# Four transformer layers with key-masked attention and MLP blocks

A Trainium2 kernel in raw Bass, and a series of changes to it. Each change is traced through the code, then its result is given.

Five engine blocks run side by side and are ordered only by semaphores: the sync queue loads weights and inputs, PE multiplies into PSUM, Activation and Vector move PSUM to SBUF and apply the functions, and Pool works on SBUF alone. Pool first fills constants such as `ident`, `ones`, `V0` and row 96 of `K0` and `Q0`, then raises `consts_ready`. The first attention runs `TILES * PAIRS`, that is 64, steps: `scores` multiplies `Q0` by `K0`, `exp0` writes `prob0`, Pool scales it, PE transposes it and multiplies it with `V0`. `K0` and `Q0` hold three 32-row blocks of split operands in rows 0 to 95, and row 96 adds the key mask. The later layers reuse the same pattern of counted waits, with `x` as the running activation and four results stored at the end.

## The inputs

The reference program's inputs, by name, type and shape:

~~~text
x: float32 [4, 256, 256]
ctx_2048: float32 [4, 64, 256]
mask_BxS2_ik0: int32 [4, 64]
mask_BxS2_bf1: bool [4, 64]
L0_xattn_q_w: float32 [256, 256]
L0_xattn_q_b: float32 [256]
L0_xattn_kv_w: float32 [256, 512]
L0_xattn_kv_b: float32 [512]
L0_xattn_out_w: float32 [256, 256]
L0_xattn_out_b: float32 [256]
L0_xattn_postnorm_w: float32 [256]
L0_xattn_mlp_w1: float32 [256, 1024]
L0_xattn_mlp_b1: float32 [1024]
L0_xattn_mlp_w2: float32 [1024, 256]
L0_xattn_mlp_b2: float32 [256]
L1_xattn_ln1_scale: float32 [256]
L1_xattn_ln1_offset: float32 [256]
L1_xattn_wq1: float32 [256, 2048]
L1_xattn_bq1: float32 [2048]
L1_xattn_wk1: float32 [256, 2048]
L1_xattn_bk1: float32 [2048]
L1_xattn_wv1: float32 [256, 2048]
L1_xattn_bv1: float32 [2048]
L1_xattn_wo1: float32 [2048, 256]
L1_xattn_bo1: float32 [256]
L1_xattn_bias_k1: float32 [1, 1, 16, 128]
L1_xattn_bias_v1: float32 [1, 1, 16, 128]
L1_xattn_ln2_scale: float32 [256]
L1_xattn_ln2_offset: float32 [256]
L1_xattn_wq2: float32 [256, 2048]
L1_xattn_bq2: float32 [2048]
L1_xattn_wk2: float32 [256, 2048]
L1_xattn_bk2: float32 [2048]
L1_xattn_wv2: float32 [256, 2048]
L1_xattn_bv2: float32 [2048]
L1_xattn_wo2: float32 [2048, 256]
L1_xattn_bo2: float32 [256]
L1_xattn_bias_k2: float32 [1, 1, 16, 128]
L1_xattn_bias_v2: float32 [1, 1, 16, 128]
L1_xattn_ln_mlp_scale: float32 [256]
L1_xattn_ln_mlp_offset: float32 [256]
L1_xattn_w_fc1: float32 [256, 1024]
L1_xattn_b_fc1: float32 [1024]
L1_xattn_w_fc2: float32 [1024, 256]
L1_xattn_b_fc2: float32 [256]
L2_xattn_ln1_w: float32 [256]
L2_xattn_ln1_b: float32 [256]
L2_xattn_q_w: float32 [256, 256]
L2_xattn_q_b: float32 [256]
L2_xattn_k_w: float32 [256, 256]
L2_xattn_k_b: float32 [256]
L2_xattn_v_w: float32 [256, 256]
L2_xattn_v_b: float32 [256]
L2_xattn_cproj_w: float32 [256, 256]
L2_xattn_cproj_b: float32 [256]
L2_xattn_ln2_w: float32 [256]
L2_xattn_ln2_b: float32 [256]
L2_xattn_fc_w: float32 [256, 1024]
L2_xattn_fc_b: float32 [1024]
L2_xattn_proj_w: float32 [1024, 256]
L2_xattn_proj_b: float32 [256]
L3_xattn_ln1_scale: float32 [256]
L3_xattn_ln1_offset: float32 [256]
L3_xattn_wq1: float32 [256, 2048]
L3_xattn_bq1: float32 [2048]
L3_xattn_wk1: float32 [256, 2048]
L3_xattn_bk1: float32 [2048]
L3_xattn_wv1: float32 [256, 2048]
L3_xattn_bv1: float32 [2048]
L3_xattn_wo1: float32 [2048, 256]
L3_xattn_bo1: float32 [256]
L3_xattn_bias_k1: float32 [1, 1, 16, 128]
L3_xattn_bias_v1: float32 [1, 1, 16, 128]
L3_xattn_ln2_scale: float32 [256]
L3_xattn_ln2_offset: float32 [256]
L3_xattn_wq2: float32 [256, 2048]
L3_xattn_bq2: float32 [2048]
L3_xattn_wk2: float32 [256, 2048]
L3_xattn_bk2: float32 [2048]
L3_xattn_wv2: float32 [256, 2048]
L3_xattn_bv2: float32 [2048]
L3_xattn_wo2: float32 [2048, 256]
L3_xattn_bo2: float32 [256]
L3_xattn_bias_k2: float32 [1, 1, 16, 128]
L3_xattn_bias_v2: float32 [1, 1, 16, 128]
L3_xattn_ln_mlp_scale: float32 [256]
L3_xattn_ln_mlp_offset: float32 [256]
L3_xattn_w_fc1: float32 [256, 1024]
L3_xattn_b_fc1: float32 [1024]
L3_xattn_w_fc2: float32 [1024, 256]
L3_xattn_b_fc2: float32 [256]
~~~

## The kernel

This version passes the check below. Parts that the changes do not touch are left out, as marked.

~~~python
import numpy as np
from contextlib import ExitStack
import concourse.bass as bass
from concourse import mybir
F32 = mybir.dt.float32
F32R = mybir.dt.float32r
I32 = mybir.dt.int32
U8 = mybir.dt.uint8
ACT = mybir.ActivationFunctionType
ALU = mybir.AluOpType
AX = mybir.AxisListType
P = 128
D = 256
DH = D // P
B = 4
S = 256
C = 64
TOK = B * S
TILES = TOK // P
H = 16
PAIRS = H // 2
HD = 16
HK = 128
F = 1024
FT = F // P
KEYS0 = S + C
VO = HD + 1
MASKED = -1.0e30
WIDTH = 4 * D + 1
RING = 4
WO = 3 * D + 1
VT0 = 5
ATTN = [("L1", 1), ("L1", 2), ("L3", 1), ("L3", 2)]
COLS = {}
def _col(name, n):
    COLS[name] = (sum(w for _, w in COLS.values()), n)
# ... lines 37 to 57 left out
NCOLS = sum(w for _, w in COLS.values())
ROWS = ["L0_out_b", "L0_mlp_b2", "L1_b_fc2", "L2_cproj_b", "L2_proj_b", "L3_b_fc2"]
UPDATES = [("L0", TILES), ("M0", B), ("T0", TILES), ("T1", TILES), ("M1", B),
           ("L2", TILES), ("M2", B), ("T2", TILES), ("T3", TILES), ("M3", B)]
def rows_before(phase):
    n = 0
    for name, k in UPDATES:
        if name == phase:
            return n
        n += k
    return n
# ... lines 69 to 75 left out
def build(nc, t):
    ctx = ExitStack()
    with ctx:
        def sb(name, shape, dt=F32):
            return ctx.enter_context(nc.sbuf_tensor(name, shape, dt))
        def sem(name):
            return ctx.enter_context(nc.semaphore(name))
# ... lines 83 to 95 left out
        def overlay(name, shape, dt):
            with nc.sbuf_tensor(name, shape, dt) as tile:
                return tile
        arena_r = overlay("arena_r", [P, 16384], F32R)
        arena = sb("arena", [P, 16384])
        A = arena[:, 0:8192].rearrange("p (d g r s k) -> p d g r s k", d=DH, g=2, r=PAIRS, s=4)
        VW = arena[:, 8192:16384].rearrange("p (b r n) -> p b r n", b=B, r=PAIRS)
# ... lines 103 to 110 left out
        HL = sb("HL", [P, DH, 2, KEYS0 + S], F32R)
        first_r = overlay("first_r", [P, 2 * 4 * KEYS0], F32R)
        K0 = first_r[:, :].rearrange("p (m j n) -> p m j n", m=2, j=4)
        PN = H * C + H
        prob = sb("prob", [P, 2, PN])
        wq = sb("wq", [P, 2, 2, D], F32R)
        VT = sb("VT", [P, 2, B * C])
        u = sb("u", [P, 2, D])
        vpart = sb("vpart", [P, 2, D])
        KC = arena[:, 9728:13824].rearrange("p (m b n) -> p m b n", m=4, b=B)
        VC = arena[:, 13824:14912].rearrange("p (b r e c) -> p b r e c", b=B, r=PAIRS, e=2)
# ... lines 122 to 140 left out
        KT = split_a[:, 0:4 * B * C].rearrange("p (k c n) -> p k c n", k=2, c=2)
# ... lines 142 to 165 left out
        ps = ctx.enter_context(nc.psum_tensor("ps", [P, 8, 512], F32))
        spare_k = nc.dram_tensor("spare_k", (B, 2, 2, P, KEYS0), F32).ap()
        spare_q = nc.dram_tensor("spare_q", (B, 2, 2, P, S), F32).ap()
        in_vec = sem("in_vec")
        in_vw0 = sem("in_vw0")
        in_kin = sem("in_kin")
        in_w0 = sem("in_w0")
        in_base = sem("in_base")
        in_w1 = sem("in_w1")
# ... lines 175 to 178 left out
        stored = sem("stored")
        pool_set = sem("pool_set")
        consts_ready = sem("consts_ready")
        mask_ready = sem("mask_ready")
        kvd_ready = sem("kvd_ready")
        xb_ready = sem("xb_ready")
        proj_ps = sem("proj_ps")
        proj_act = sem("proj_act")
        proj_dve = sem("proj_dve")
        s0_ps = sem("s0_ps")
        nb_ready = sem("nb_ready")
        p0_ready = sem("p0_ready")
        hl_out = [sem(f"hl_out{i}") for i in range(2)]
        in_k0 = [sem(f"in_k0_{i}") for i in range(2)]
        in_q0 = [sem(f"in_q0_{i}") for i in range(2)]
        q0_set = sem("q0_set")
        w0_scaled = sem("w0_scaled")
        base_ps = sem("base_ps")
        base_copied = sem("base_copied")
        hl_ready = sem("hl_ready")
        v0_ps = sem("v0_ps")
        v0_ready = sem("v0_ready")
        pv0_ps = sem("pv0_ps")
        o0_ready = sem("o0_ready")
        rinv0_ready = sem("rinv0_ready")
        w0_pool = sem("w0_pool")
        t0_ps = sem("t0_ps")
        pt0_ready = sem("pt0_ready")
        kv_ps = sem("kv_ps")
# ... lines 208 to 260 left out
        def col(name, i=0, n=1):
            at = COLS[name][0] + i
            return cols[:, at:at + n]
        PASSES = ((0, 0), (0, 1), (1, 0))
        HALF = H // 2 * C
# ... lines 266 to 271 left out
        TURN_M = ((7, 7), (5, 5), (4, 2), (5, 5))
        def turn_bank(l, b):
            return TURN_M[l][b] if b < 2 else 4
        JOBS = [("kc", m) for m in range(4)] + [("vc", b) for b in range(B)]
        NJ = len(JOBS)
        def step0(n):
            quad, s = n // 4, n % 4
            return quad // 4, 2 * (quad % 4) + s % 2, s // 2
        def base0_out(t):
            bank = 7 - t if t < 4 else 7
            return ps[:, bank, 0:S] if t % 2 else ps[:, bank, 0:KEYS0]
        def v0_out(b, j):
            if j < 2:
                return ps[:, 7 if b else 3, 256 * j:256 * j + 256]
            return ps[:, 7 if b else 2, 0:P]
        block = ctx.enter_context(nc.Block())
        SEQ = (0, 1, 3, 4)
        @block.sync
        def _(sp):
            sp.dma_start(w0, t["w0"]).then_inc(in_base, 16)
            sp.dma_start(kinT[:, :, 0, :], t["kinT"][:, :, 0, :]).then_inc(in_base, 16)
            sp.dma_start(cols[:, :], t["cols"]).then_inc(in_vec, 16)
            sp.dma_start(mask_i[:, :], t["mask_i"]).then_inc(in_vec, 16)
            sp.dma_start(mask_u[:, :], t["mask_u"]).then_inc(in_vec, 16)
            sp.dma_start(bo[:, :, :], t["bo"]).then_inc(in_vec, 16)
            sp.dma_start(arena[:, 10752:11264].rearrange("p (d n) -> p d n", d=DH), t["vw0"]).then_inc(in_vw0, 16)
            sp.dma_start(kinT[:, :, 1:B, :], t["kinT"][:, :, 1:B, :]).then_inc(in_kin, 16)
            sp.dma_start(ctxT[:, :, :, :], t["ctxT"]).then_inc(in_w0, 16)
            sp.dma_start(ow0, t["ow0"]).then_inc(in_w0, 16)
            sp.dma_start(x[:, :, :], t["x"]).then_inc(in_w0, 16)
            sp.dma_start(brow[:, :, :], t["brow"]).then_inc(in_w0, 16)
            def load_mlp(l):
                if l > 0:
                    sp.wait_ge(rows_done, rows_before(f"M{l - 1}") + B)
                sp.dma_start(w1[:, :, :], t["w1"][l]).then_inc(in_w1, 16)
                sp.dma_start(w2[:, :, :], t["w2"][l]).then_inc(in_w2, 16)
            def load_keys(a):
                if a >= 2:
                    sp.wait_ge(wq_ready, (a - 1) * H)
                sp.dma_start(lnb[:, a % 2, :, 0:D], t["lnb"][a]).then_inc(in_ln, 16)
                for h in range(H):
                    n = a * H + h
                    if n >= RING:
                        sp.wait_ge(vw_ps, n - RING + 1)
                        sp.wait_ge(vpart_ready, n - RING + 1)
                    sp.dma_start(ring[:, n % RING, :], t["heads"][a, h]).then_inc(in_ring[n % RING], 16)
            def spread0(b, m):
                q = 2 * b + m
                for w, (spare, at) in enumerate(((spare_k, slice(0, KEYS0)), (spare_q, slice(KEYS0, KEYS0 + S)))):
                    sp.wait_ge(hl_ready, 2 * q + w + 1)
                    sp.dma_start(spare[b, m].rearrange("c p n -> p c n"), HL[:, m, :, at].bitcast(F32))\
                        .then_inc(hl_out[w], 16)
                if b >= 1:
                    sp.wait_ge(s0_ps, 16 * (b - 1) + 8 * m + 8)
                if q == 0:
                    sp.wait_ge(mask_ready, 1)
                    sp.wait_ge(consts_ready, 1)
                sp.dma_start(K0[96:97, m, :, 0:C].bitcast(F32),
                             mask0[96:97, b * C:(b + 1) * C].bitcast(F32).unsqueeze(1).broadcast_to([1, 4, C]))\
                    .then_inc(in_k0[m], 16)
                sp.wait_ge(hl_out[0], 16 * (q + 1))
                for block, part in enumerate((0, 1, 0)):
                    sp.dma_start(K0[32 * block:32 * block + 32, m, :, :].bitcast(F32),
                                 spare_k[b, m, part].rearrange("(j q) n -> q j n", j=4)).then_inc(in_k0[m], 16)
                sp.wait_ge(hl_out[1], 16 * (q + 1))
                if q == 0:
                    sp.wait_ge(q0_set, 1)
                for block, part in enumerate((0, 0, 1)):
                    for e in range(2):
                        at = 32 * block + 16 * e
                        sp.dma_start(Q0[at:at + 16, m, :, e, :].bitcast(F32),
                                     spare_q[b, m, part].rearrange("(j e q) n -> e q j n", j=4, e=2)[e])\
                            .then_inc(in_q0[m], 16)
            spread0(0, 0)
            spread0(0, 1)
            load_mlp(0)
            for b in range(1, B):
                spread0(b, 0)
                spread0(b, 1)
            sp.wait_ge(s0_ps, TILES * PAIRS)
            load_keys(0)
            load_mlp(1)
            load_keys(1)
            sp.wait_ge(vw_ps, 2 * H)
            sp.wait_ge(vpart_ready, 2 * H)
            sp.dma_start(wp2, t["wp2"]).then_inc(in_l2, 16)
            sp.dma_start(vw2, t["vw2"]).then_inc(in_l2, 16)
            sp.wait_ge(rows_done, rows_before("M1"))
            sp.dma_start(ctxD, t["ctxD"]).then_inc(in_l2, 16)
            load_mlp(2)
            sp.wait_ge(rows_done, rows_before("M2"))
            load_keys(2)
            load_mlp(3)
            load_keys(3)
            for b in range(B):
                sp.wait_ge(rows_done, rows_before("M3") + b + 1)
                sp.dma_start(t["out"][b], x[:, 2 * b:2 * b + 2, :]).then_inc(stored, 16)
            sp.wait_ge(stored, 16 * B)
        @block.gpsimd
        def _(pool):
            g = nc.gpsimd
            g.memset(K0[96:97, :, :, :].bitcast(F32), 0.0).then_inc(pool_set, 1)
            g.memset(Q0[96:97, :, :, :, :].bitcast(F32), 1.0).then_inc(pool_set, 1)
            pool.wait_ge(pool_set, 2)
            g.memset(ident[:, :], 0.0).then_inc(pool_set, 1)
            g.memset(ones[:, :], 1.0).then_inc(pool_set, 1)
            g.memset(e16q[:, :], 0.0).then_inc(pool_set, 1)
            g.memset(V0, 0.0).then_inc(pool_set, 1)
            pool.wait_ge(pool_set, 6)
            g.affine_select(out=ident[:, :], in_=ident[:, :], compare_op=ALU.not_equal, fill=1.0,
                            base=0, pattern=[[-1, P]], channel_multiplier=1).then_inc(pool_set, 1)
            g.memset(e16q[:, :].rearrange("p (q r) -> p q r", q=4)[:, :, HD:HD + 1], 1.0).then_inc(pool_set, 1)
            g.memset(lnb[:, :, 1, D:D + 1], 1.0).then_inc(pool_set, 1)
            pool.wait_ge(pool_set, 9)
            g.memset(neg_half[:, :], -0.5).then_inc(consts_ready, 1)
            pool.wait_ge(consts_ready, 1)
            def add_row(dst, n, name):
                g.tensor_tensor(dst[:, n, :], x[:, n, :], brow[:, ROWS.index(name), :], ALU.add).then_inc(xb_ready, 1)
            pool.wait_ge(in_vec, 64)
            def keys(a, heads):
                scale, shift = lnb[:, a % 2, 0, 0:D], lnb[:, a % 2, 1, 0:D]
                for h in heads:
                    n = a * H + h
                    k = n % 2
                    if h == 0:
                        pool.wait_ge(in_ln, 16 * (a + 1))
                        g.tensor_tensor(shift, shift, scale, ALU.subtract).then_inc(g_ready, 1)
                    pool.wait_ge(in_ring[n % RING], 16 * (n // RING + 1))
                    if n >= 2:
                        pool.wait_ge(wq_ready, n - 1)
                    g.tensor_tensor(u[:, k, :], ring[:, n % RING, 512:768], scale, ALU.mult).then_inc(u_ready, 1)
                    pool.wait_ge(vpart_ready, n + 1)
                    if h == 0:
                        if a > 0:
                            pool.wait_ge(crow_ps, a)
                        g.tensor_copy(vacc[:, :], vpart[:, k, :]).then_inc(vacc_ready, 1)
                    else:
                        pool.wait_ge(vacc_ready, n)
                        g.tensor_tensor(vacc[:, :], vacc[:, :], vpart[:, k, :], ALU.add).then_inc(vacc_ready, 1)
            def split_weights(l, j):
                c, high = j // 2, j % 2 == 0
                part = slice(c % 2 * 512, c % 2 * 512 + 512)
                two = slice(2 * (c - 4), 2 * (c - 4) + 2)
                w = w1[:, c // 2, part] if c < 4 else w2[:, two, :]
                wH = w1H[:, c // 2, part] if c < 4 else w2H[:, two, :]
                wL = w1L[:, c // 2, part] if c < 4 else w2L[:, two, :]
                if j == 0:
                    pool.wait_ge(in_w1, 16 * (l + 1))
                if j == 8:
                    pool.wait_ge(in_w2, 16 * (l + 1))
                if high:
                    g.tensor_copy(wH, w).then_inc(w_step, 1)
                else:
                    pool.wait_ge(w_step, 8 * l + c + 1)
                    g.tensor_tensor(wL, w, wH.bitcast(F32), ALU.subtract).then_inc(w_split, 1)
            def power(phase, i, width):
                n, k = norms_before(phase) + i, i % 2
                pool.wait_ge(var_ready, n + 1)
                g.tensor_tensor(rstd[:, k, 0:width], var[:, k, 0:width], neg_half[:, 0:width], ALU.pow)\
                    .then_inc(rstd_ready, 1)
            pool.wait_ge(in_w0, 16 * 4)
            for n in range(TILES * PAIRS):
                pool.wait_ge(rinv0_ready, n + 1)
                w = prob0[:, n % 4, :].rearrange("p (e c) -> p e c", e=2)
                g.tensor_tensor(w, w, rinv[:, n % 2, 0:2].unsqueeze(2).broadcast_to([P, 2, KEYS0]), ALU.mult)\
                    .then_inc(w0_pool, 1)
                if n < TILES:
                    add_row(x0, n, "L0_out_b")
                if 24 <= n < 56 and n % 2 == 0:
                    split_weights(0, (n - 24) // 2)
                if n in (53, 55):
                    power("M0", (n - 53) // 2, 2)
            def first_norms(a):
                power(f"T{a}", 0, 1)
                power(f"T{a}", 1, 1)
            def tokens(a):
                for n in range(TILES):
                    k = n % 2
                    if n + 2 < TILES:
                        power(f"T{a}", n + 2, 1)
                    if n == 0:
                        pool.wait_ge(crow_ready, a + 1)
                    pool.wait_ge(z_ready, SEQ[a] * TILES + n + 1)
                    g.tensor_tensor(x[:, n, :], x[:, n, :], crow[:, :], ALU.add).then_inc(xb_ready, 1)
                    pool.wait_ge(rinv_ready, 8 * a + n + 1)
                    pm = prob[:, k, 0:HALF].rearrange("p (h c) -> p h c", c=C)
                    g.tensor_tensor(pm, pm, rinv[:, k, 0:H // 2].unsqueeze(2).broadcast_to([P, H // 2, C]), ALU.mult)\
                        .then_inc(p_ready, 1)
                    if a % 2 == 1:
                        split_weights(a, 2 * n)
                        split_weights(a, 2 * n + 1)
                    if a % 2 == 1 and n >= TILES - 3 and n < TILES - 1:
                        power(f"M{a}", n - (TILES - 3), 2)
            def mlp_rows(l, name):
                for b in range(B):
                    if b + 2 < B:
                        power(f"M{l}", b + 2, 2)
                    for n in (2 * b, 2 * b + 1):
                        if l > 0:
                            pool.wait_ge(zm_ready, l * B + b + 1)
                        add_row(x, n, name)
                    for pair in range(FT // 2):
                        two = slice(2 * pair, 2 * pair + 2)
                        pool.wait_ge(hid_ready, (l * B + b) * FT + 2 * pair + 2)
                        g.tensor_tensor(hidL[:, (b + 1) % 2, two, :], hid[:, (b + 1) % 2, two, :], hidH[:, b % 2, two, :].bitcast(F32),
                                        ALU.subtract).then_inc(hidL_ready, 1)
                    if l == 1 and b == 1:
                        pool.wait_ge(rows_done, rows_before("M1"))
                        g.memset(arena[:, 9728:14912], 0.0).then_inc(kc_step, 1)
                        pool.wait_ge(kc_step, 1)
                        g.memset(VC[0:C, :, :, 0, HD:VO], 1.0).then_inc(kc_clear, 1)
                        pool.wait_ge(kc_clear, 1)
                        g.memset(VC[C:P, :, :, 1, HD:VO], 1.0).then_inc(kc_clear, 1)
                        pool.wait_ge(kc_clear, 2)
            pool.wait_ge(xb_ready, TILES)
            mlp_rows(0, "L0_mlp_b2")
            keys(0, range(2))
# ... lines 489 to 498 left out
            for n in range(TILES):
                if n + 2 < TILES:
                    power("L2", n + 2, 1)
                pool.wait_ge(z_ready, 2 * TILES + n + 1)
                add_row(x, n, "L2_cproj_b")
                if n >= 4:
# ... lines 505 to 519 left out
        def _(pe):
            mm = nc.tensor.matmul
            def project():
                for n, (kind, i) in enumerate(JOBS):
# ... lines 524 to 526 left out
                    if kind == "kc":
                        for d in range(DH):
                            mm(o[:, 0:B * C], wp2[:, d, 512 + i * P:512 + (i + 1) * P], ctxT[:, 0, d, :],
                               start=(d == 0), stop=False)
                        mm(o[:, 0:B * C], e16q[:, :], mask2[:, :], start=False, stop=True).then_inc(proj_ps, 1)
                    else:
                        for d in range(DH):
# ... lines 534 to 580 left out
            def attend0():
                N = TILES * PAIRS
                def base(t):
# ... lines 584 to 586 left out
                    for d in range(DH):
                        last = mm(base0_out(t), w0[:, w, d, m * P:(m + 1) * P], kinT[:, d, b, C * w:KEYS0],
                                  start=(d == 0), stop=(d == 1))
                    last.then_inc(base_ps, 1)
                def values_of(b, j):
                    o = v0_out(b, j)
                    if j < 2:
                        for v in range(2):
                            for d in range(DH):
                                at = C * j + v * P
                                last = mm(o[:, v * P:(v + 1) * P], kinT[:, d, b, at:at + P], vw0[:, d, :, j, :],
                                          start=(d == 0), stop=(d == 1))
                    else:
                        for d in range(DH):
                            mm(o[0:C, 0:P], kinT[:, d, b, S:KEYS0], vw0[:, d, :, 0, :], start=(d == 0), stop=(d == 1))
                            last = mm(o[C:P, 0:P], kinT[:, d, b, 0:C], vw0[:, d, :, 1, :], start=(d == 0), stop=(d == 1))
                    last.then_inc(v0_ps, 1)
                def scores(n):
                    b, r, u = step0(n)
                    m, j = r // 4, r % 4
                    if n % 8 == 0:
                        pe.wait_ge(in_k0[m], 64 * (b + 1))
                        pe.wait_ge(in_q0[m], 96 * (b + 1))
                    if n == 1:
                        pe.wait_ge(v0_ready, 3)
                    if n >= 2:
                        pe.wait_ge(p0_ready, n - 1)
                    for e in range(2):
                        last = mm(ps[:, 2 * (n % 2) + e, 0:KEYS0], Q0[0:97, m, j, e, u * P:(u + 1) * P],
                                  K0[0:97, m, j, :], start=True, stop=True)
                    last.then_inc(s0_ps, 1)
                def turn(n):
                    pe.wait_ge(w0_pool, n + 1)
                    if n == 0:
                        pe.wait_ge(hl_ready, 4)
                    else:
                        pe.wait_ge(pt0_ready, n)
                    for c in range(VT0):
                        last = nc.tensor.transpose(ps[:, 4 + c // 4, (c % 4) * P:(c % 4 + 1) * P],
                                                   prob0[:, n % 4, c * P:(c + 1) * P], ident[:, :])
                    last.then_inc(t0_ps, 1)
                def values(n):
                    pe.wait_ge(pt0_ready, n + 2)
                    if n % 16 == 0:
                        pe.wait_ge(v0_ready, 3 * (n // 16) + 3)
                    if n % 8 == 0 and n > 0:
                        pe.wait_ge(o0_ready, n // 8)
                    for c in range(VT0):
                        for i in (n, n + 1):
                            b, r, u = step0(i)
                            at = slice(32 * (r % 4), 32 * (r % 4) + 32)
                            last = mm(ps[at, 6, u * P:(u + 1) * P], V0[:, b, c, r, :], pT0[:, i % 4, c, :],
                                      start=(c == 0), stop=(c == VT0 - 1))
                    last.then_inc(pv0_ps, 1)
                def output(g):
                    if g == 0:
                        pe.wait_ge(in_w0, 16 * 4)
                    pe.wait_ge(o0_ready, 2 * (g // 2 + 1))
                    bank = 6 if g == TILES - 2 else 7
# ... lines 646 to 649 left out
                def aside(step, b):
                    more = b + 1 < B
                    t = 4 * (b + 1)
                    if step == 0 and more:
                        pe.wait_ge(in_kin, 16)
                        pe.wait_ge(v0_ready, 3 * b + 3)
                        base(t)
# ... lines 657 to 685 left out
                for j in range(3):
                    values_of(0, j)
                pe.wait_ge(consts_ready, 1)
                for i in range(N + 4):
                    if i < N:
# ... lines 691 to 730 left out
            def keys(a, seq):
                l, i = ATTN[a]
                def products(h):
                    n = a * H + h
                    k = n % 2
                    pe.wait_ge(k_rest, n + 1)
                    pe.wait_ge(wq_ready, n + 1)
                    if n >= 2:
                        pe.wait_ge(a_act, n - 1)
                    for d in range(DH):
                        for p, (c, e) in enumerate(PASSES):
                            last = mm(ps[:, 2 + k, d * B * C:(d + 1) * B * C], wq[:, k, c, d * P:(d + 1) * P], KT[:, k, e, :],
                                      start=(p == 0), stop=(p == 2))
                    last.then_inc(a_ps, 1)
                    pe.wait_ge(v_ready, n + 1)
                    if h == 0:
                        pe.wait_ge(rows_done, rows_before(f"T{a}"))
                    if n >= 2:
                        pe.wait_ge(vw_act, n - 1)
                        pe.wait_ge(vw_dve, n - 1)
                    for g in range(2):
                        last = mm(ps[:, 4 + k, g * D:(g + 1) * D], VT[:, k, g * P:(g + 1) * P],
                                  ring[:, n % RING, WO:WO + D], start=True, stop=True)
                    last.then_inc(vw_ps, 1)
                for h in range(H):
                    if h >= 1 and h + 1 < H:
                        heads_kv(a, h + 1)
                    products(h)
                    if h == 0:
                        turn_z(0, seq * TILES, bank=6)
            def tokens(a, seq):
                base = seq * TILES
                pe.wait_ge(a_act, H * (a + 1))
                def constant_row():
# ... lines 765 to 767 left out
                    mm(ps[:, 6, 0:D], ones[:, :], vacc[:, :], start=True, stop=False)
                    mm(ps[:, 6, 0:D], ones[0:1, :], bo[:, a, :], start=False, stop=True).then_inc(crow_ps, 1)
                def scores(g):
                    n, k, b = base + g, g % 2, g // 2
                    pe.wait_ge(h_ready, n + 1)
                    if g >= 1:
                        pe.wait_ge(s_used, n)
                    sl = slice(2 * (b % 2), 2 * (b % 2) + 2)
                    for half in range(2):
                        cols_of = slice(4 * half, 4 * half + 4)
                        for d in range(DH):
                            last = mm(ps[:, half, :], hT[:, k, d, 0:P],
                                      A[:, d, b // 2, cols_of, sl, :].rearrange("p r s k -> p r (s k)"),
                                      start=(d == 0), stop=(d == 1))
                        last.then_inc(s_half if half == 0 else s_ps, 1)
# ... lines 783 to 845 left out
                def scores(g):
                    k, b = g % 2, g // 2
                    pe.wait_ge(q_ready, g + 1)
                    for m in range(4):
                        last = mm(ps[:, m, 0:4 * C], qT2[:, k, m, :], KC[:, m, b, :], start=True, stop=True)
                    last.then_inc(s_ps, 1)
# ... lines 852 to 867 left out
                def output(g):
                    pe.wait_ge(oT_ready, g + 1)
                    for d in range(DH):
                        last = mm(ps[:, 3, 256:512], oT[:, g % 2, d, :], vw2[:, 1, d, :], start=(d == 0), stop=(d == 1))
                    last.then_inc(o_ps, 1)
# ... lines 873 to 958 left out
                                cols[at, c:c + 1])
                return last
            ov = o[:, 0:D].rearrange("p (r e c) -> p r e c", r=PAIRS, e=2)
            copy(VC[0:C, i, :, 0, 0:HD], ov[0:C, :, 0, :], None)
            return copy(VC[C:P, i, :, 1, 0:HD], ov[C:P, :, 1, :], None)
        @block.scalar
        def _(act):
            a_ = nc.scalar.activation
            def copy(out, in_, bias):
                if bias is None:
                    return a_(out, in_, ACT.Copy)
                return a_(out, in_, ACT.Identity, bias=bias)
            act.wait_ge(in_vec, 64)
            def base0(t):
                m, w = t // 2 % 2, t % 2
                b, at = t // 4, slice(KEYS0, KEYS0 + S) if w else slice(0, KEYS0)
                act.wait_ge(base_ps, t + 1)
                if b >= 1:
                    act.wait_ge(hl_out[w], 16 * (2 * (b - 1) + m + 1))
                if t == 1:
                    act.wait_ge(w0_scaled, 2)
                a_(HL[:, m, 0, at], base0_out(t), ACT.Identity,
                   bias=qb0[:, m:m + 1] if w else col("L0_k_b", m)).then_inc(base_copied, 1)
            def values_of0(b, j):
                act.wait_ge(v0_ps, 3 * b + max(j, 1) + 1)
                o = v0_out(b, j)
                if j < 2:
                    last = a_(V0[:, b, 3 * j:3 * j + 2, :, HD * j:HD * j + HD],
                              o.rearrange("p (t r c) -> p t r c", t=2, r=PAIRS), ACT.Copy)
                else:
                    a_(V0[0:C, b, 2, :, 0:HD], o[0:C, 0:P].rearrange("p (r c) -> p r c", r=PAIRS), ACT.Copy)
                    last = a_(V0[C:P, b, 2, :, HD:2 * HD], o[C:P, 0:P].rearrange("p (r c) -> p r c", r=PAIRS), ACT.Copy)
                last.then_inc(v0_ready, 1)
            def exp0(n):
                act.wait_ge(nb_ready, n + 1)
                if n >= 2:
                    act.wait_ge(rinv0_ready, n - 1)
                if n >= 4:
                    act.wait_ge(t0_ps, n - 3)
                for e in range(2):
                    last = a_(prob0[:, n % 4, e * KEYS0:(e + 1) * KEYS0], ps[:, 2 * (n % 2) + e, 0:KEYS0], ACT.Exp,
                              bias=nb[:, n % 2, e:e + 1], scale=-1.0, accum_out=sm[:, n % 2, e:e + 1])
                last.then_inc(p0_ready, 1)
            def values0(half):
                b, d = half // 2, half % 2
                act.wait_ge(pv0_ps, 4 * (half + 1))
                if b >= 2 and d == 0:
                    act.wait_ge(o_ps, 2 * (b - 1))
                a_(oT0[:, b % 2, :, d, :], ps[:, 6, 0:2 * P].rearrange("p (u n) -> p u n", u=2), ACT.Identity,
                   bias=col("L0_v_b", d)).then_inc(o0_ready, 1)
            def turned_o(n, bias, at):
                k = n % 2
                act.wait_ge(oT_ps, n + 1)
                for d in range(DH):
                    last = a_(oT[:, k, d, :], ps[:, 7, at + d * P:at + (d + 1) * P], ACT.Identity, bias=col(bias, d))
                last.then_inc(oT_ready, 1)
            MLP = (("L0_postnorm_w", "zero", "L0_mlp_b1", ACT.Gelu_apprx_tanh),
# ... lines 1016 to 1018 left out
            def turned_m(l, b):
# ... lines 1020 to 1022 left out
                for dst in (hT, hH):
                    for d in range(DH):
                        last = a_(dst[:, k, d, :], ps[:, turn_bank(l, b), d * 256:(d + 1) * 256], ACT.Identity,
                                  scale=col(scale, d), bias=col(offset, d))
                last.then_inc(hm_ready, 1)
            def gelus(l, b, fs):
                n = l * B + b
                _, _, bias, gelu = MLP[l]
                for f in fs:
                    if f % 2 == 0:
                        act.wait_ge(f1_ps, n * FT + f + 2)
                    a_(hidH[:, b % 2, f, :], up_slot(l, b, f), gelu, bias=col(bias, f))
                    a_(hid[:, (b + 1) % 2, f, :], up_slot(l, b, f), gelu, bias=col(bias, f)).then_inc(hid_ready, 1)
                    if f == FT // 2 - 1 and 1 <= b < B - 1:
                        turned_m(l, b + 1)
            N = TILES * PAIRS
            for t in range(4):
                base0(t)
            act.wait_ge(consts_ready, 1)
            for j in range(3):
                values_of0(0, j)
            for i in range(N + 4):
                step, b = i % 16, i // 16
                if i < N:
                    exp0(i)
                if b + 1 < B:
                    if step in (0, 2, 8, 10):
                        base0(4 * (b + 1) + (0, 2, 8, 10).index(step))
                    elif step == 12:
                        values_of0(b + 1, 0)
                        values_of0(b + 1, 1)
                    elif step == 14:
                        values_of0(b + 1, 2)
                if i == N - 1:
                    turned_m(0, 0)
                elif i == N + 1:
                    gelus(0, 0, range(0, 4))
                    turned_m(0, 1)
                elif i == N + 2:
                    gelus(0, 0, range(4, FT))
                if i >= 11 and i % 8 == 3:
                    values0(i // 8 - 1)
            def plus_one(n, bank=7):
                act.wait_ge(zT_ps, n + 1)
                a_(hT[:, n % 2, :, 0:P], ps[:, bank, 0:D].rearrange("p (d n) -> p d n", d=DH), ACT.Identity,
                   bias=ones[:, 0:1]).then_inc(h_ready, 1)
            def scaled(n, scale, offset, bank=7):
                k = n % 2
# ... lines 1071 to 1075 left out
            def mlp(l):
                for b in range(1, B):
                    if b >= 2:
                        act.wait_ge(f2_ps, l * B + b - 1)
                    gelus(l, b, range(FT))
            def keys(a, seq):
                l, i = ATTN[a]
                if a == 0:
                    act.wait_ge(kvd_ready, 1)
                for step in range(H + 1):
                    n = a * H + step
                    k = n % 2
                    if step < H:
                        act.wait_ge(kv_ps, n + 1)
                        if n >= 2:
                            act.wait_ge(a_ps, n - 1)
                        a_(KT[:, k, 0, :], ps[:, k, 0:B * C], ACT.Identity, bias=kvd[:, 0, n:n + 1]).then_inc(k_ready, 1)
                        if n >= 2:
                            act.wait_ge(vw_ps, n - 1)
                        a_(VT[:, k, :], ps[:, k, 256:512], ACT.Identity, bias=kvd[:, 1, n:n + 1]).then_inc(v_ready, 1)
                        if n >= 2:
                            act.wait_ge(vacc_ready, n - 1)
                        a_(vpart[:, k, :], ring[:, n % RING, WO:WO + D], ACT.Copy, scale=col(f"{l}_bias_v{i}", step))\
                            .then_inc(vpart_ready, 1)
                    if step >= 1:
                        n, h = n - 1, step - 1
                        k = n % 2
                        act.wait_ge(a_ps, n + 1)
                        slots = slice(0, 4, 3) if h % 2 == 0 else slice(1, 3)
                        a_(A[:, :, :, h // 2, slots, :].rearrange("p d g s k -> p (d g) s k"),
                           ps[:, 2 + k, :].rearrange("p (dg s k) -> p dg s k", dg=4, s=2), ACT.Copy).then_inc(a_act, 1)
                        act.wait_ge(vw_ps, n + 1)
                        a_(VW[C:P, 1 - h % 2:B:2, h // 2, :], ps[C:P, 4 + k, :].rearrange("p (g n) -> p g n", g=2),
                           ACT.Copy).then_inc(vw_act, 1)
                    if step == 1:
                        plus_one(seq * TILES, bank=6)
            def tokens(a, seq):
# ... lines 1113 to 1121 left out
                for g in range(TILES):
                    n, k = base + g, g % 2
                    act.wait_ge(sub_half, 8 * a + g + 1)
                    a_(prob[:, k, 0:HALF], prob[:, k, 0:HALF], ACT.Exp, scale=scale).then_inc(e_half, 1)
                    if g >= 1:
                        turned_p(g - 1)
                    act.wait_ge(s_used, n + 1)
                    a_(prob[:, k, H * C:PN], mx2[:, k, :], ACT.Exp, scale=-scale)
                    a_(prob[:, k, HALF:H * C], prob[:, k, HALF:H * C], ACT.Exp, scale=scale).then_inc(e_ready, 1)
                    if g + 1 < TILES:
                        plus_one(base + g + 1)
# ... lines 1133 to 1188 left out
        def _(dve):
            v = nc.vector
            steps = [0]
            def link(ins):
                steps[0] += 1
                ins.then_inc(dve_step, 1)
                dve.wait_ge(dve_step, steps[0])
            def copy(out, in_, bias):
                if bias is None:
                    return v.tensor_copy(out, in_)
                return v.tensor_scalar(out, in_, bias, None, ALU.add)
            v.memset(Q0[0:96, :, :, :, :].bitcast(F32), 0.0).then_inc(q0_set, 1)
            dve.wait_ge(in_base, 32)
            v.tensor_scalar(w0[:, 1, :, :], w0[:, 1, :, :], -1.0 / HD, None, ALU.mult).then_inc(w0_scaled, 1)
# ... lines 1203 to 1209 left out
            link(v.tensor_copy(mask2[:, :], mask_u[:, :]))
            v.tensor_scalar(mask2[:, :], mask2[:, :], 0.0, MASKED, ALU.is_equal, ALU.mult).then_inc(mask_ready, 1)
            def split0(t):
                m, w = t // 2 % 2, t % 2
# ... lines 1214 to 1220 left out
            def max0(n):
# ... lines 1222 to 1224 left out
                j = 2 * (n % 2)
                v.tensor_reduce(nb[:, n % 2, :], ps[:, j:j + 2, 0:KEYS0], AX.X, ALU.min).then_inc(nb_ready, 1)
            def copy0(n):
                dve.wait_ge(t0_ps, n + 1)
# ... lines 1229 to 1238 left out
            def rows0(g):
                dve.wait_ge(o_ps, g + 1)
                dve.wait_ge(xb_ready, g + 1)
                bank = 6 if g == TILES - 2 else 7
                v.tensor_tensor(x0[:, g, :], ps[:, bank, 256:512], x0[:, g, :], ALU.add).then_inc(rows_done, 1)
            def spread(src, k, u, rms):
                if rms:
# ... lines 1246 to 1250 left out
            def normalise(dst, src, k, u, rms):
                if rms:
                    return v.tensor_scalar(dst, src, rstd[:, k, u:u + 1], None, ALU.mult)
                return v.tensor_scalar(dst, src, mv[:, k, u, 0:1], rstd[:, k, u:u + 1], ALU.subtract, ALU.mult)
            def mlp_spread(l, b):
                src, rms = (x0, True) if l == 0 else (x, False)
                for u in range(2):
                    last = spread(src[:, 2 * b + u, :], b % 2, u, rms)
                last.then_inc(var_ready, 1)
# ... lines 1260 to 1270 left out
            def mlp_split(l, b):
                dve.wait_ge(hm_ready, l * B + b + 1)
                v.tensor_tensor(hL[:, b % 2, :, :], hT[:, b % 2, :, :], hH[:, b % 2, :, :].bitcast(F32), ALU.subtract)\
                    .then_inc(hs_ready, 1)
            N = TILES * PAIRS
# ... lines 1276 to 1312 left out
            def keys_rest(a, h):
                n = a * H + h
                dve.wait_ge(v_ready, n + 1)
                v.scalar_tensor_tensor(KT[:, n % 2, 1, :], ps[:, n % 2, 0:B * C], kvd[:, 0, n:n + 1],
                                       KT[:, n % 2, 0, :].bitcast(F32), ALU.add, ALU.subtract).then_inc(k_rest, 1)
            def mlp(l):
                base = l * B
                def add(b):
                    dve.wait_ge(f2_ps, base + b + 1)
                    dve.wait_ge(xb_ready, TILES * XB_AT[f"M{l}"] + 2 * b + 2)
                    v.tensor_tensor(x[:, 2 * b:2 * b + 2, :], ps[:, 5:7, 0:D], x[:, 2 * b:2 * b + 2, :], ALU.add)\
                        .then_inc(rows_done, 1)
# ... lines 1325 to 1349 left out
            def keys(a, seq):
                dve.wait_ge(rows_done, rows_before(f"T{a}"))
                tile_spread(0)
                tile_spread(1)
                tile_z(f"T{a}", seq * TILES, 0)
                for h in range(H):
                    n = a * H + h
                    k, par = n % 2, h % 2
                    if h + 1 < H:
                        weights(a, h + 1)
                        keys_rest(a, h + 1)
                    dve.wait_ge(vw_ps, n + 1)
                    v.tensor_copy(VW[0:C, par:B:2, h // 2, :], ps[0:C, 4 + k, :].rearrange("p (g n) -> p g n", g=2))\
                        .then_inc(vw_dve, 1)
            def tile_spread(g):
                spread(x[:, g, :], g % 2, 0, False).then_inc(var_ready, 1)
# ... lines 1366 to 1379 left out
                    def of(stats, half):
                        return stats[:, k, part[half]].unsqueeze(2).broadcast_to([P, H // 2, C])
# ... lines 1382 to 1403 left out
                def add(g):
                    dve.wait_ge(o_ps, TILES + base + g + 1)
                    dve.wait_ge(xb_ready, TILES * XB_AT[f"T{a}"] + g + 1)
                    v.tensor_tensor(x[:, g, :], ps[:, 6, 0:D], x[:, g, :], ALU.add).then_inc(rows_done, 1)
# ... lines 1408 to 1432 left out
            def attend2(seq):
# ... lines 1434 to 1439 left out
                def queries(g):
                    dve.wait_ge(q_ps, g + 1)
                    v.tensor_tensor(qT2[:, g % 2, :, :], ps[:, 4, :].rearrange("p (m n) -> p m n", m=4),
                                    col("L2_q_b", 0, 4).unsqueeze(2).broadcast_to([P, 4, P]), ALU.add)\
                        .then_inc(q_ready, 1)
                def values(g):
# ... lines 1446 to 1450 left out
                    v.tensor_tensor(on[:, k, :].rearrange("p (q h c) -> p q h c", q=2, h=PAIRS), o[:, :, :, 0:HD],
                                    rk.unsqueeze(3).broadcast_to([P, 2, PAIRS, HD]), ALU.mult).then_inc(on_ready, 1)
                tile_z("L2", base + 2, 2)
                queries(0)
# ... lines 1455 to 1489 left out
            XB_AT = {"M0": 1, "T0": 2, "T1": 3, "M1": 4, "L2": 5, "M2": 6, "T2": 7, "T3": 8, "M3": 9}
# ... lines 1491 to 1505 left out
def _halves(w):
    return np.ascontiguousarray(np.asarray(w).reshape(-1, P, w.shape[-1]).transpose(1, 0, 2))
def _padded(w):
    out = np.zeros((w.shape[0], H, 32), w.dtype)
    out[:, :, :HD] = w.reshape(w.shape[0], H, HD)
    return out.reshape(w.shape[0], H * 32)
def _padded_bias(v, row16):
    out = np.zeros((H, 32), v.dtype)
    out[:, :HD] = v.reshape(H, HD)
    out[:, HD] = row16
    return out.reshape(4, P).T
# ... lines 1517 to 1570 left out
def kernel(**inputs):
# ... lines 1572 to 1575 left out
    for name, a in _layout(inputs).items():
        a = np.ascontiguousarray(a)
        arrays[f"in_{name}_dram"] = a
        t[name] = nc.dram_tensor(f"in_{name}_dram", a.shape, mybir.dt.from_np(a.dtype), kind="ExternalInput").ap()
# ... lines 1580 to 1582 left out
    out = nc.dram_tensor("out_0_dram", (B, S, D), F32, kind="ExternalOutput").ap()
# ... lines 1584 to 1588 left out
~~~

## The check

Each version is built for the chip and then run in the instruction-level simulator with its race detector on. The run must end, and the outputs must be finite and agree with the reference within bounds. A version can fail by a data race (a PSUM bank conflict among them), a semaphore race, a deadlock, NaN or inf, wrong values, a read of memory that it has not written, or a refusal by the build. The simulator fills memory that was never written with NaN and refuses most reads of bytes that still belong to an earlier tile.

## Change 1, to the kernel above

~~~diff
--- before.py
+++ after.py
@@ -192,6 +192,7 @@
         in_k0 = [sem(f"in_k0_{i}") for i in range(2)]
         in_q0 = [sem(f"in_q0_{i}") for i in range(2)]
         q0_set = sem("q0_set")
+        k0_mask = sem("k0_mask")
         w0_scaled = sem("w0_scaled")
         base_ps = sem("base_ps")
         base_copied = sem("base_copied")
@@ -323,12 +324,6 @@
                         .then_inc(hl_out[w], 16)
                 if b >= 1:
                     sp.wait_ge(s0_ps, 16 * (b - 1) + 8 * m + 8)
-                if q == 0:
-                    sp.wait_ge(mask_ready, 1)
-                    sp.wait_ge(consts_ready, 1)
-                sp.dma_start(K0[96:97, m, :, 0:C].bitcast(F32),
-                             mask0[96:97, b * C:(b + 1) * C].bitcast(F32).unsqueeze(1).broadcast_to([1, 4, C]))\
-                    .then_inc(in_k0[m], 16)
                 sp.wait_ge(hl_out[0], 16 * (q + 1))
                 for block, part in enumerate((0, 1, 0)):
                     sp.dma_start(K0[32 * block:32 * block + 32, m, :, :].bitcast(F32),
@@ -388,6 +383,13 @@
             def add_row(dst, n, name):
                 g.tensor_tensor(dst[:, n, :], x[:, n, :], brow[:, ROWS.index(name), :], ALU.add).then_inc(xb_ready, 1)
             pool.wait_ge(in_vec, 64)
+            def mask_row(b, m):
+                g.tensor_copy(K0[96:97, m, :, 0:C], mask0[96:97, b * C:(b + 1) * C].unsqueeze(1).broadcast_to([1, 4, C]))\
+                    .then_inc(k0_mask, 1)
+            pool.wait_ge(mask_ready, 1)
+            mask_row(0, 0)
+            mask_row(0, 1)
+            pool.wait_ge(k0_mask, 2)
             def keys(a, heads):
                 scale, shift = lnb[:, a % 2, 0, 0:D], lnb[:, a % 2, 1, 0:D]
                 for h in heads:
@@ -435,6 +437,10 @@
                 w = prob0[:, n % 4, :].rearrange("p (e c) -> p e c", e=2)
                 g.tensor_tensor(w, w, rinv[:, n % 2, 0:2].unsqueeze(2).broadcast_to([P, 2, KEYS0]), ALU.mult)\
                     .then_inc(w0_pool, 1)
+                if n % 16 == 8 and n // 16 + 1 < B:
+                    mask_row(n // 16 + 1, 0)
+                elif n % 16 == 0 and n > 0:
+                    mask_row(n // 16, 1)
                 if n < TILES:
                     add_row(x0, n, "L0_out_b")
                 if 24 <= n < 56 and n % 2 == 0:
@@ -605,8 +611,9 @@
                     b, r, u = step0(n)
                     m, j = r // 4, r % 4
                     if n % 8 == 0:
-                        pe.wait_ge(in_k0[m], 64 * (b + 1))
+                        pe.wait_ge(in_k0[m], 48 * (b + 1))
                         pe.wait_ge(in_q0[m], 96 * (b + 1))
+                        pe.wait_ge(k0_mask, 2 * b + m + 1)
                     if n == 1:
                         pe.wait_ge(v0_ready, 3)
                     if n >= 2:
@@ -1038,7 +1045,6 @@
             N = TILES * PAIRS
             for t in range(4):
                 base0(t)
-            act.wait_ge(consts_ready, 1)
             for j in range(3):
                 values_of0(0, j)
             for i in range(N + 4):
~~~

The change writes the mask row of `K0` with `mask_row` on Pool instead of a DMA, counts it on `k0_mask`, and drops Activation's `consts_ready` wait. Two things are to be checked: whether each `mask_row` lands after the last `scores` read of the old row and before the first of the new, and whether Pool's memset of `V0` is ordered before the `values_of0` writes.

`mask_row(0, 0)` and `mask_row(0, 1)` bring `k0_mask` to 1 and 2; the loop adds 3 at n = 8, 4 at n = 16, up to 8 at n = 48. `scores` waits for `2 * b + m + 1`, the count of its own row. The rewrite at n = 8 follows `pool.wait_ge(rinv0_ready, n + 1)`, which also releases the product over what `exp0(8)` wrote. Matmuls complete in program order, so `scores` 0 to 7 are over. Against PE the row is ordered.

`g.memset(V0, 0.0).then_inc(pool_set, 1)` is Pool's sixth memset. `values_of0(0, 0)` writes `V0` behind `v0_ps` at 2, raised by PE in `values_of(0, j)`, which PE issues ahead of its own `pe.wait_ge(consts_ready, 1)`. With Activation's `consts_ready` wait gone, that count says nothing about Pool. Two writes to `V0` are unordered, and a late zero can wipe out values.

The loop holds a second fault: `mask_row` writes partition 96 alone, which can fall to another Q7 core, with no wait after the 128-partition product, where core 6 writes that block. Step 8 comes after `V0` is first written.

Verdict: it fails with a data race.

Result: the version failed with a data race.

~~~text
RaceCondition: Single-core race (core 0)
WRITE(arena) without proper synchronization with prior op WRITE(arena) which is Pool instruction #10, but this WRITE is only synchronized with Pool instructions through #4.
Prior Instruction I-417 :  PL Memset out=[dt.float32@arena_set+5632:[[16384, 128], [1, 5120]]] mode=Const constant=0  update:S[pool_set]++1
Current Instruction I-7229 : ACT Activation wait:S[v0_ps]>=2 out=[dt.float32@arena_set+5632:[[16384, 128], [32, 16], [1, 16]]] in=[dt.float32@ps_set+1536:[[4096, 128], [1, 256]], 0, 1, 0] func=ActivationFunctionType.Copy  update:S[v0_ready]++1
~~~

## Change 2, to the kernel above

~~~diff
--- before.py
+++ after.py
@@ -334,8 +334,6 @@
                     sp.dma_start(K0[32 * block:32 * block + 32, m, :, :].bitcast(F32),
                                  spare_k[b, m, part].rearrange("(j q) n -> q j n", j=4)).then_inc(in_k0[m], 16)
                 sp.wait_ge(hl_out[1], 16 * (q + 1))
-                if q == 0:
-                    sp.wait_ge(q0_set, 1)
                 for block, part in enumerate((0, 0, 1)):
                     for e in range(2):
                         at = 32 * block + 16 * e
~~~

The change removes the sync queue's wait on `q0_set` before its first DMAs into `Q0`. Two things are to be checked: whether the counts of `hl_ready` and `mask_ready` already awaited there imply that the vector engine's memset of `Q0[0:96]` has finished, and whether `scores`, through its wait on `in_q0`, still sees the zeros in the rows that no DMA fills.

`v.memset(Q0[0:96, :, :, :, :].bitcast(F32), 0.0).then_inc(q0_set, 1)` is Vector's first instruction. `mask_ready` is raised much further down the same strict FIFO queue: the scaling of `w0` and `link(v.tensor_copy(mask2[:, :], mask_u[:, :]))` stand between, and `link` holds the queue until that copy has completed. The sync queue passes `sp.wait_ge(mask_ready, 1)` at `q == 0`, before its first DMA into `Q0`. `mask_ready` alone carries the order, without `hl_ready`.

The six DMAs per `m` write rows `32 * block + 16 * e` onward, 16 rows each and only in plane `e`. The other 16 rows of each block keep the zeros, and later batches rewrite the same rows. `scores` waits for `in_q0[m]` at `96 * (b + 1)`, six times 16 per batch. Those DMAs were issued after `mask_ready`, so PE's reads follow the memset too. Row 96 belongs to Pool, and `sp.wait_ge(consts_ready, 1)` remains.

Verdict: it passes the check.

Result: the version passed the check.

## Change 3, to the kernel above

~~~diff
--- before.py
+++ after.py
@@ -429,7 +429,6 @@
                 pool.wait_ge(var_ready, n + 1)
                 g.tensor_tensor(rstd[:, k, 0:width], var[:, k, 0:width], neg_half[:, 0:width], ALU.pow)\
                     .then_inc(rstd_ready, 1)
-            pool.wait_ge(in_w0, 16 * 4)
             for n in range(TILES * PAIRS):
                 pool.wait_ge(rinv0_ready, n + 1)
                 w = prob0[:, n % 4, :].rearrange("p (e c) -> p e c", e=2)
~~~

The change removes Pool's wait for `in_w0` to reach 64 before its loop over the first attention's steps. Two things are to be checked: whether the `rinv0_ready` wait ahead of the first `add_row(x0, n, "L0_out_b")` implies that the loads of `x` and `brow` have landed, and whether every later reader of the `in_w0` loads is ordered after them without Pool's wait.

`x` and `brow` are the third and fourth loads on `in_w0`, issued on the sync queue before `spread0(0, 0)`. That function later stores `HL` over 128 partitions on the same queue and waits at `sp.wait_ge(hl_out[0], 16 * (q + 1))`. A DMA with 128 outermost on both sides, as here, uses all 16 engines. The Trainium skill, "DMA: Bandwidth & Descriptors", says that each engine's semaphore write lands only after every earlier write from that engine. A count of 16 there means that `x` and `brow` have landed.

Three of the four `K0` DMAs follow that wait, `scores(0)` waits for `in_k0[0]` at 64, and `exp0(0)` reads its scores. Pool's product over `prob0[:, 0, :]`, which `exp0(0)` writes, hangs on `rinv0_ready` at 1 alone. The first `add_row(x0, n, "L0_out_b")` comes behind that same wait, hence after the loads.

Later readers are covered as well. Pool's further `add_row` calls follow in program order. `output` keeps its own `pe.wait_ge(in_w0, 16 * 4)` before `ow0`. `rows0` on Vector waits for `xb_ready`. All of them stand after the landing.

Verdict: it passes the check.

Result: the version passed the check.

## Change 4, to the kernel above

~~~diff
--- before.py
+++ after.py
@@ -370,13 +370,13 @@
         @block.gpsimd
         def _(pool):
             g = nc.gpsimd
+            g.memset(ones[:, :], 1.0).then_inc(pool_set, 1)
+            g.memset(V0, 0.0).then_inc(pool_set, 1)
+            g.memset(ident[:, :], 0.0).then_inc(pool_set, 1)
+            g.memset(e16q[:, :], 0.0).then_inc(pool_set, 1)
+            pool.wait_ge(pool_set, 4)
             g.memset(K0[96:97, :, :, :].bitcast(F32), 0.0).then_inc(pool_set, 1)
             g.memset(Q0[96:97, :, :, :, :].bitcast(F32), 1.0).then_inc(pool_set, 1)
-            pool.wait_ge(pool_set, 2)
-            g.memset(ident[:, :], 0.0).then_inc(pool_set, 1)
-            g.memset(ones[:, :], 1.0).then_inc(pool_set, 1)
-            g.memset(e16q[:, :], 0.0).then_inc(pool_set, 1)
-            g.memset(V0, 0.0).then_inc(pool_set, 1)
             pool.wait_ge(pool_set, 6)
             g.affine_select(out=ident[:, :], in_=ident[:, :], compare_op=ALU.not_equal, fill=1.0,
                             base=0, pattern=[[-1, P]], channel_multiplier=1).then_inc(pool_set, 1)
~~~

The change reorders Pool's opening memsets, putting `ones`, `V0`, `ident` and `e16q` before the row-96 memsets of `K0` and `Q0`, with a wait at 4 between. Two things are to be checked: whether every wait on a `pool_set` count still covers the buffers used after it, and whether the `K0` and `Q0` memsets finish before the DMAs and `scores` that touch row 96.

The new order counts `ones` 1, `V0` 2, `ident` 3, `e16q` 4, then after the wait `K0` 5 and `Q0` 6. Six increments still precede `pool.wait_ge(pool_set, 6)`, so `affine_select` finds `ident` zeroed and the memset of 1.0 into `e16q` finds its zeros written. The new wait at 4 keeps the 128-partition memsets apart from the memsets of partition 96, and the wait at 6 does the same on the other side. Three more increments reach 9. Every printed wait on `pool_set` is Pool's own; other engines use `consts_ready`.

`consts_ready` is raised by the `neg_half` memset, issued behind `pool.wait_ge(pool_set, 9)`, so it covers both row-96 memsets. The sync queue passes `sp.wait_ge(consts_ready, 1)` at `q == 0` before the mask DMA into `K0[96:97, m, :, 0:C]`. The `Q0` DMAs touch only rows 0 to 95. PE has its own `pe.wait_ge(consts_ready, 1)` ahead of the loop with `scores`. Activation waits on it too before `values_of0(0, j)` writes `V0`. Each reader and writer of row 96 stays behind the memsets.

Verdict: it passes the check.

Result: the version passed the check.

## Change 5, to the kernel above

~~~diff
--- before.py
+++ after.py
@@ -382,7 +382,7 @@
                             base=0, pattern=[[-1, P]], channel_multiplier=1).then_inc(pool_set, 1)
             g.memset(e16q[:, :].rearrange("p (q r) -> p q r", q=4)[:, :, HD:HD + 1], 1.0).then_inc(pool_set, 1)
             g.memset(lnb[:, :, 1, D:D + 1], 1.0).then_inc(pool_set, 1)
-            pool.wait_ge(pool_set, 9)
+            pool.wait_ge(pool_set, 7)
             g.memset(neg_half[:, :], -0.5).then_inc(consts_ready, 1)
             pool.wait_ge(consts_ready, 1)
             def add_row(dst, n, name):
~~~

The change lowers Pool's `pool_set` wait before the `neg_half` memset, which raises `consts_ready`, from 9 to 7. Two things are to be checked: whether `consts_ready` at 1 still means that the `affine_select` into `ident` has finished before `turn` reads it, and whether the memsets of 1.0 into `e16q` and `lnb[:, :, 1, D:D + 1]` are ordered before their readers.

Behind `pool.wait_ge(pool_set, 6)` Pool issues `affine_select` (count 7), the memset of 1.0 into `e16q` (8) and the memset into `lnb[:, :, 1, D:D + 1]` (9). The Trainium skill, "GPSIMD Engine Reference", states that each Q7 core takes every instruction in turn and that an instruction completes when all eight cores are done with it. The `e16q` memset cannot complete before `affine_select`, so a count of 7 means that `ident` is finished. PE passes `pe.wait_ge(consts_ready, 1)` ahead of the loop with `turn`, and the transposes read a complete `ident`.

The same rule covers the other two. The `neg_half` memset is issued after them, and every core finishes its share of `e16q` and `lnb` before its share of `neg_half`. `consts_ready` at 1 therefore stands after counts 8 and 9. `project` reads `e16q` on PE, well after PE's wait. The load `sp.dma_start(lnb[:, a % 2, :, 0:D], t["lnb"][a])` leaves column D alone. `weights` on Vector reads `lnb` after `rows0`, which waits for Pool's `xb_ready`, issued behind `pool.wait_ge(consts_ready, 1)`.

Verdict: it passes the check.

Result: the version passed the check.
